# A change to a kernel

A Trainium2 kernel in raw Bass. Each change is traced through the code before it is run; then its result is given, and at the end why.

## The inputs

From the reference program:

~~~python
kernel_name = 'mk_recurrent_d2_jaxref_r8_7746d0'
~~~

The reference program's inputs, by name, type and shape:

~~~text
L0_attn_x: float32 [16, 256, 128]
L0_attn_Wq: float32 [128, 128]
L0_attn_bq: float32 [128]
L0_attn_Wk: float32 [128, 128]
L0_attn_bk: float32 [128]
L0_attn_Wv: float32 [128, 128]
L0_attn_bv: float32 [128]
L0_attn_Wo: float32 [128, 128]
L0_attn_bo: float32 [128]
L0_attn_rel_bias: float32 [16, 257]
L0_ffn_W1: float32 [8, 128, 512]
L0_ffn_b1: float32 [8, 512]
L0_ffn_W2: float32 [8, 512, 128]
L0_ffn_b2: float32 [8, 128]
L0_ffn_gate_W: float32 [128, 8]
L0_ffn_shared_W: float32 [128, 128]
L0_ffn_shared_b: float32 [128]
L0_ffn_gamma: float32 [128]
L0_ffn_beta: float32 [128]
L1_attn_norm_weight: float32 [128]
L1_attn_w_qkv: float32 [384, 128]
L1_attn_temperature: float32 [8, 1, 1]
L1_attn_w_out: float32 [128, 128]
L1_ffn_rW1: float32 [128, 256]
L1_ffn_rb1: float32 [256]
L1_ffn_rW2: float32 [256, 4]
L1_ffn_rb2: float32 [4]
L1_ffn_We1: float32 [4, 128, 512]
L1_ffn_be1: float32 [4, 512]
L1_ffn_We2: float32 [4, 512, 128]
L1_ffn_be2: float32 [4, 128]
~~~

## The kernel

This version passes the check below. Parts that the changes do not touch are left out, as marked.

~~~python
import concourse.bass as bass
from concourse import mybir
from contextlib import ExitStack
NB, S, D = 16, 256, 128
P = 128
T = NB * S // P
H0, DK = 16, 8
MAXREL = 128
NREL = 2 * MAXREL + 1
E0, E1, HID = 8, 4, 512
HC = HID // P
# ... lines 12 to 17 stand in the diff
TOK = NB * S
EROWS = 4
NOWHERE = 1e6
def tiles_for(experts):
    n = (TOK * TOPK - experts) // TS + experts
    return -(-n // NWB) * NWB
NJ0, NJ1 = tiles_for(E0), tiles_for(E1)
# ... lines 25 to 28 left out
TERMS = sum(n for _, _, n in RUNS)
STK = (TERMS + 1) * DK
STORES = 2 * len(RUNS)
HALF = P // 2
BW = S + P
# ... lines 34 to 37 left out
QSCALE = float(DK) ** -0.5
OFF = -1e30
class Steps:
    def __init__(self, eng, sem):
        self.eng, self.sem, self.base, self.k, self.it, self.per = eng, sem, 0, 0, None, 0
    def did(self, ins):
        self.k += 1
        return ins.then_inc(self.sem, 1)
    def sync(self):
        at = self.base + self.k
        self.eng.wait_ge(self.sem, at if self.it is None else self.it * self.per + at)
# ... lines 49 to 56 left out
def staged(eng, stages):
    head = 2 * -(-max(lag for _, lag in stages) // 2)
# ... lines 59 to 64 left out
    with eng.Fori(0, (NB - head) // 2) as it:
        for v in range(2):
            for stage, lag in stages:
                at = head + v - lag
                stage(it * 2 + at, at % 2, it + at // 2)
    for i in range(NB, NB + max(lag for _, lag in stages)):
        peeled(i)
def some(ap, at, n):
    return ap[:, at:at + n] if isinstance(at, int) else ap[:, bass.ds(at, n)]
def one(ap, at):
    return ap[:, at, :] if isinstance(at, int) else ap[:, bass.ds(at, 1), :].rearrange("p o d -> p (o d)")
def over(ap, n):
    return bass.AP(tensor=ap.tensor, offset=ap.offset, ap=list(ap.ap) + [[0, n]])
def mid(ap, n):
    a = list(ap.ap)
    return bass.AP(tensor=ap.tensor, offset=ap.offset, ap=[a[0], [0, n]] + a[1:])
def build(nc, x, wpack, vectors, shb, relb, wcat0, wcat1, out):
    fp32, bf16, i32, u32 = mybir.dt.float32, mybir.dt.bfloat16, mybir.dt.int32, mybir.dt.uint32
    ALU, ACT, AX = mybir.AluOpType, mybir.ActivationFunctionType, mybir.AxisListType
    ext_dram = nc.dram_tensor("ext_dram", [2, H0, EXT], fp32, kind="Internal").ap()
# ... lines 85 to 87 left out
    ctx = ExitStack()
    with ctx:
        def sb(name, shape, dt=fp32):
            return ctx.enter_context(nc.sbuf_tensor(name, shape, dt))
        def sem(name):
            return ctx.enter_context(nc.semaphore(name))
# ... lines 94 to 102 left out
        biasT = sb("biasT", [P, H0, BW])
        biasA = sb("biasA", [P, H0, BW], bf16)
        packed = sb("packed", [P, WPACK])
        at = 0
        parts = []
        for n in PACK:
            parts.append(packed[:, at:at + n])
            at += n
# ... lines 111 to 117 left out
        ext_sb = sb("ext_sb", [H0, EXT])
        extr_sb = sb("extr_sb", [H0, EXT])
# ... lines 120 to 122 left out
        identb = sb("identb", [P, P], bf16)
# ... lines 124 to 153 left out
        work = sb("work", [P, 13312])
        def carve():
            at = [0]
            def take(n, dt=fp32):
                words = n if dt == fp32 else n // 2
                a = work[:, at[0]:at[0] + words]
                at[0] += words
                assert at[0] <= 13312, at
                return a if dt == fp32 else a.bitcast(dt)
# ... lines 163 to 180 stand in the diff
        wb = [take(WROW) for _ in range(NWB)]
        xg = [take(2 * XW).rearrange("p (s w) -> p s w", s=2) for _ in range(2)]
        hb = [take(HC * TS).rearrange("p (c s) -> p c s", c=HC) for _ in range(2)]
        yb = [take(2 * D).rearrange("p (s d) -> p s d", s=2) for _ in range(2)]
        yid = [take(2).bitcast(i32) for _ in range(NWB)]
        yw = [take(2) for _ in range(NWB)]
        take = carve()
        cc = [take(D) for _ in range(2)]
        uu = take(NB * D).rearrange("p (b o) -> p b o", b=NB)
        pr = [take(2 * D) for _ in range(2)]
        x2 = [take(2 * D).rearrange("p (j d) -> p j d", j=2) for _ in range(2)]
        x2T = [take(2 * P) for _ in range(2)]
        nsq = take(2 * NB).rearrange("p (b k) -> p b k", b=NB)
        rin = take(2 * NB).rearrange("p (b k) -> p b k", b=NB)
        nt1, nt2 = take(2 * NB), take(2 * NB)
        gk = [take(D) for _ in range(2)]
        gm = [take(D) for _ in range(2)]
        at1 = [take(D) for _ in range(2)]
        an = [take(D) for _ in range(2)]
        ms = [take(D) for _ in range(2)]
        ps_ = [take(D) for _ in range(2)]
# ... lines 202 to 215 stand in the diff
        block = ctx.enter_context(nc.Block())
        def phase_sems(phase, l, names):
            return {n: sem(f"{phase}{l}_{n}") for n in names}
        PRE = ["xs", "xs_saved", "T", "xT", "gs", "lg"]
        pre = [phase_sems("pre", 0, PRE + ["sh", "shg", "qkv", "qkf", "v", "split", "pieces", "stored0", "stored1"]),
               phase_sems("pre", 1, PRE + ["rh1", "rhs"])]
        ROU = ["lgx", "exped", "A", "cum", "routed", "scattered"]
# ... lines 223 to 228 left out
        s_out, s_x2 = sem("out_stored"), sem("x_back")
        A0 = phase_sems("attend", 0, ["init", "stk00", "stk01", "stk10", "stk11", "v_sb", "A", "Ared", "mT", "nmT", "M0", "M1", "B", "S", "E", "PV", "oTs",
                                      "To", "on", "Tn", "onT", "wo", "s", "s2"])
        A1 = phase_sems("attend", 1, ["x2", "C", "Cs", "U", "pr", "nn", "nns",
                            "x2b", "T", "x2T", "G", "gk", "GT", "gm", "mx", "exp", "rs", "an", "M", "Ms", "Pm", "Ps", "F", "s"])
# ... lines 234 to 236 left out
        def _(sp):
# ... lines 238 to 241 left out
            for dst, src in ((packed[:, :], wpack), (vec[:, :], vectors.partition_broadcast(P)),
                             (shb_sb[:, :], shb.unsqueeze(0))):
                sp.dma_start(dst, src).then_inc(s_w, 16)
# ... lines 245 to 248 left out
            sp.dma_start(strip, bass.AP(tensor=ext_dram.tensor, offset=0, ap=[[1, P], [EXT, H0], [1, BW]])
# ... lines 250 to 258 left out
            with sp.Fori(0, NB // 2) as it:
                for u in range(2):
                    b = it * 2 + u
                    sp.wait_ge(pre[0]["pieces"], b + 1)
                    for i in range(2):
                        r = 0
                        for qp, kp, n in RUNS:
                            dst = stk_dram[i, bass.ds(b * D, D), r:r + n, :]
                            src = pieces[u][:, kp:kp + n, S:2 * S] if i else bass.AP(
                                tensor=pieces[u].tensor, offset=pieces[u].offset + qp * 2 * S,
                                ap=[list(pieces[u].ap)[0], [0, n], [1, S]])
                            sp.dma_start(dst, src).then_inc(pre[0][f"stored{u}"], 16)
                            r += n
            sp.dma_start(biasT[:, :, :], bass.AP(tensor=ext_dram.tensor, offset=H0 * EXT, ap=[[1, P], [EXT, H0], [1, BW]])
# ... lines 273 to 279 stand in the diff
                    rows = slice(e * HALF, e * HALF + STK)
                    ts = slice(g * 4, g * 4 + 4)
                    def src(i):
# ... lines 283 to 289 stand in the diff
                    sp.dma_start(qst[u][e * HALF + STK - 1:e * HALF + STK, g * 4:g * 4 + 4, :],
                                 nmaxT[g][e:H0 // 2:2, :]).then_inc(A0[f"M{g}"], 16)
            for b in range(2):
                for g in range(2):
                    load_stacks(b, b, g)
            store_empty(0)
            place_maxima(0, 0, 0)
            with sp.Fori(0, NB // 2 - 1) as it:
# ... lines 298 to 307 stand in the diff
            place_maxima(NB - 1, 1, 1)
            store_empty(1)
            for l, nj in enumerate((NJ0, NJ1)):
                m = moe[l]
                xgv = xg_dram[l].rearrange("(j s p) w -> j p s w", s=2, p=P)
                wcat = (wcat0, wcat1)[l]
                def load(j, v):
# ... lines 315 to 317 left out
                    src = xgv[j] if isinstance(j, int) else xgv[bass.ds(j, 1)].rearrange("o p s w -> p (o s) w")
                    sp.dma_start(xg[u], src).then_inc(m[f"xg{u}"], 16)
                    sp.wait_ge(m["y"], j + 1)
                    at = widx[0:1, j:j + 1] if isinstance(j, int) else widx[0:1, bass.ds(j, 1)]
                    row = sp.value_load(at, min_val=0, max_val=((E0, E1)[l] - 1) * P)
                    sp.dma_start(wb[v], wcat[bass.ds(row, P), :]).then_inc(m[f"W{v}"], 16)
# ... lines 324 to 330 stand in the diff
                sp.wait_ge(m["stored0"], 16 * nj)
                sp.wait_ge(m["stored1"], 16 * nj)
                yv = yg_dram[l][0:TOPK * TOK, :].rearrange("(k t p) d -> p k t d", k=TOPK, p=P)
                for q in range(4):
                    for k in range(TOPK):
                        sp.dma_start(yy[:, k, q * 8:q * 8 + 8, :], yv[:, k, q * 8:q * 8 + 8, :]).then_inc(com[l][f"g{q}"], 16)
# ... lines 337 to 342 left out
        def _(pool):
# ... lines 344 to 376 left out
            g.tensor_copy(identb[:, :], ident[:, :]).then_inc(s_c, 1)
            def save(l):
                m = pre[l]
                with pool.Fori(0, NB // 2) as it:
                    for u in range(2):
                        b = it * 2 + u
                        pool.wait_ge(m["xs"], b + 1)
                        g.tensor_copy(xn_sb[l][:, bass.ds(b * 2, 2), 0:D], xs[u][:, :, :]).then_inc(m["xs_saved"], 1)
            def route_and_scatter(l):
# ... lines 386 to 388 left out
                for k in range(TOPK):
                    st.did(g.tensor_scalar(xn_sb[l][:, :, D], tokf[:, :], float(k * TOK), None, ALU.add))
                    st.link(g.tensor_copy(xn_sb[l][:, :, D + 1], wk[k][:, :]))
                    for t in range(T):
                        g.indirect_dma_start(
                            out=xg_dram[l], out_offset=bass.IndirectOffsetOnAxis(ap=sloti[k][:, t:t + 1].bitcast(u32), axis=0),
                            in_=xn_sb[l][:, t, :], in_offset=None).then_inc(rou[l]["scattered"], 16)
                    pool.wait_ge(rou[l]["scattered"], 16 * T * (k + 1))
            def store_outputs(l, nj):
                m = moe[l]
                with pool.Fori(0, nj // NWB) as it:
                    for v in range(NWB):
                        j, u = it * NWB + v, v % 2
                        outputs = pool.to_reg(j + 5)
                        pool.wait_ge(m["ids"], 3 + v)
                        pool.wait_ge(m["y"], outputs)
                        for s_ in range(2):
                            g.indirect_dma_start(
                                out=yg_dram[l], out_offset=bass.IndirectOffsetOnAxis(ap=yid[v][:, s_:s_ + 1].bitcast(u32), axis=0),
                                in_=yb[u][:, s_, :], in_offset=None).then_inc(m[f"stored{u}"], 16)
# ... lines 409 to 416 stand in the diff
            route_and_scatter(1)
            store_outputs(1, NJ1)
        @block.tensor
        def _(pe):
            mm, tr = nc.tensor.matmul, nc.tensor.transpose
            pe.wait_ge(s_c, 10)
            pe.wait_ge(s_w, 16 * NW)
            def pre_pe(l):
                m = pre[l]
                def transposes(b, u, turn):
                    pe.wait_ge(m["xs"], b + 1)
                    pe.wait_ge(m["xT"], b + 1)
                    tr(bank[u][:, 0:P], xs[u][:, 0, :], ident[:, :])
                    tr(bank[u][:, P:2 * P], xs[u][:, 1, :], ident[:, :]).then_inc(m["T"], 1)
                def project(b, u, turn):
                    pe.wait_ge(m["xT"], b + 3)
                    pe.wait_ge(m["qkf"], b + 1)
                    for i in range(2):
                        last = mm(bank[6 + u][:, i * S:(i + 1) * S], wqk_sb[:, i * D:(i + 1) * D], xT[u][:, :],
                                  start=True, stop=True)
                    last.then_inc(m["qkv"], 1)
# ... lines 438 to 440 left out
                    for j in range(2):
                        mm(bank[2 + u][:, S + j * D:S + (j + 1) * D], xT[u][:, j * P:(j + 1) * P], wv_sb[:, :],
                           start=True, stop=True)
                        mm(bank[2 + u][:, j * E0:(j + 1) * E0], xT[u][:, j * P:(j + 1) * P], gate_sb[:, :],
                           start=True, stop=True)
                        o = bank[4 + u][:, j * D:(j + 1) * D]
                        mm(o, xT[u][:, j * P:(j + 1) * P], shw_sb[:, :], start=True, stop=False)
                        last = mm(o, ones[0:1, :], shb_sb[:, :], start=False, stop=True)
                    last.then_inc(m["gs"], 1)
                def router_hidden(b, u, turn):
                    pe.wait_ge(m["xT"], b + 3)
                    pe.wait_ge(m["rhs"], b + 1)
                    for c in range(2):
                        last = mm(bank[4 + u][:, c * S:(c + 1) * S], rw1_sb[:, c * P:(c + 1) * P], xT[u][:, :],
                                  start=True, stop=True)
                    last.then_inc(m["rh1"], 1)
                def router_logits(b, u, turn):
                    pe.wait_ge(m["rhs"], b + 3)
                    pe.wait_ge(m["lg"], b + 1)
                    for j in range(2):
                        for c in range(2):
                            last = mm(bank[2 + u][:, j * E1:(j + 1) * E1], rh[u][:, c, j * P:(j + 1) * P],
                                      rw2_sb[:, c, :], start=(c == 0), stop=(c == 1))
                    last.then_inc(m["gs"], 1)
# ... lines 465 to 467 left out
                    staged(pe, [(transposes, 1), (router_hidden, 2), (router_logits, 3)])
            def route_pe(l, ne):
                pe.wait_ge(rou[l]["A"], 1)
                pe.wait_ge(pre[l]["lg"], 2 + NB)
                mm(bank[0][:, 0:T * ne], below[:, :], rt[3][:, 0:T * ne], start=True, stop=True)
                mm(bank[1][:, 0:T * ne], ones[:, :], rt[3][:, 0:T * ne], start=True, stop=True).then_inc(rou[l]["cum"], 1)
# ... lines 474 to 517 stand in the diff
                last.then_inc(a["To"], 1)
            def transpose_back(b):
                pe.wait_ge(a["on"], b * 2 + 2)
                for q in range(2):
                    last = tr(PX[:, q * P:(q + 1) * P], on[:, q, :], ident[:, :])
                last.then_inc(a["Tn"], 1)
            def project_out(b):
                pe.wait_ge(a["onT"], b + 1)
# ... lines 526 to 566 stand in the diff
            project_out(NB - 1)
            def experts(l, nj):
                m = moe[l]
                XT, HP, YP = bank[0:2], (bank[2:4], bank[4:6]), bank[6:8]
                def transposes(j, u, half):
                    pe.wait_ge(m[f"xg{u}"], half * 16 + 16)
                    pe.wait_ge(m["xT"], j + 1)
                    tr(XT[u][:, 0:P], xg[u][:, 0, 0:D], ident[:, :])
                    tr(XT[u][:, P:2 * P], xg[u][:, 1, 0:D], ident[:, :]).then_inc(m["T"], 1)
                def up(j, v, fourth):
# ... lines 577 to 580 left out
                    for c in range(HC):
                        last = mm(HP[u][c // 2][:, (c % 2) * TS:(c % 2 + 1) * TS], wb[v][:, c * P:(c + 1) * P], xT[u][:, :],
                                  start=True, stop=True)
                        if c % 2:
                            last.then_inc(m["up"], 1)
                def down(j, v):
# ... lines 587 to 589 left out
                    for s_ in range(2):
                        for c in range(HC):
                            last = mm(YP[u][:, s_ * D:(s_ + 1) * D], hb[u][:, c, s_ * P:(s_ + 1) * P],
                                      wb[v][:, HID + c * D:HID + (c + 1) * D], start=(c == 0), stop=(c == HC - 1))
                    last.then_inc(m["down"], 1)
# ... lines 595 to 616 left out
            a = A1
            pe.wait_ge(s_wf, 1)
            def gram(b, u, turn):
                pe.wait_ge(a["x2"], b + 1)
                pe.wait_ge(a["Cs"], b + 1)
                for j in range(2):
                    last = mm(bank[u][:, 0:D], x2[u][:, j, :], x2[u][:, j, :], start=(j == 0), stop=(j == 1))
                last.then_inc(a["C"], 1)
            def gram_times_weights(b, u, turn):
                pe.wait_ge(a["Cs"], b + 3)
                pe.wait_ge(a["pr"], b + 1)
                mm(bank[2 + u][:, 0:2 * D], cc[u], wqk1_sb[:, :], start=True, stop=True).then_inc(a["U"], 1)
            def norms(b, u, turn):
                pe.wait_ge(a["pr"], b + 3)
                pe.wait_ge(a["nns"], b + 1)
                for k in range(2):
                    last = mm(bank[4 + u][:, k:k + 1], pr[u][:, k * D:(k + 1) * D], ones[:, 0:1], start=True, stop=True)
                last.then_inc(a["nn"], 1)
            staged(pe, [(gram, 1), (gram_times_weights, 2), (norms, 3)])
            pe.wait_ge(a["nns"], NB + 2)
            def similarity(b, u, turn):
                pe.wait_ge(a["gk"], b + 1)
                mm(bank[2 + u][:, 0:D], wqk1_sb[:, D:2 * D], one(uu, b), start=True, stop=True).then_inc(a["G"], 1)
            def transpose_similarity(b, u, turn):
                pe.wait_ge(a["gk"], b + 3)
                pe.wait_ge(a["gm"], b + 1)
                tr(bank[4 + u][:, 0:P], gk[u], ident[:, :]).then_inc(a["GT"], 1)
            def weights_times_out(b, u, turn):
                pe.wait_ge(a["an"], b + 3)
                pe.wait_ge(a["Ms"], b + 1)
                mm(bank[6][:, 0:D], an[u], wo1_sb[:, :], start=True, stop=True).then_inc(a["M"], 1)
            def times_values(b, u, turn):
                pe.wait_ge(a["Ms"], b + 2)
                pe.wait_ge(a["Ps"], b + 1)
                mm(bank[1][:, 0:D], wv1_sb[:, :], ms[u], start=True, stop=True).then_inc(a["Pm"], 1)
            def transpose_rows(b, u, turn):
                pe.wait_ge(a["x2b"], b + 1)
                pe.wait_ge(a["x2T"], b + 2)
                tr(bank[0][:, 0:P], x2[u][:, 0, :], ident[:, :])
                tr(bank[0][:, P:2 * P], x2[u][:, 1, :], ident[:, :]).then_inc(a["T"], 1)
            def rows_times_all(b, u, turn):
# ... lines 658 to 660 left out
                for j in range(2):
                    last = mm(bank[7][:, j * D:(j + 1) * D], x2T[u][:, j * P:(j + 1) * P], ps_[u], start=True, stop=True)
                last.then_inc(a["F"], 1)
            staged(pe, [(similarity, 0), (transpose_similarity, 1), (weights_times_out, 3), (transpose_rows, 4),
                        (times_values, 4), (rows_times_all, 5)])
            experts(1, NJ1)
        @block.scalar
        def _(act):
            A = nc.scalar.activation
            act.sem_inc(pre[0]["xT"], 2)
# ... lines 671 to 678 stand in the diff
                act.sem_inc(A1[n], c)
            act.wait_ge(s_w, 16 * NW)
            A(et_c, temp_c, ACT.Exp).then_inc(s_act, 1)
            act.wait_ge(s_wf, 1)
            def pre_act(l):
                m = pre[l]
                def transposed(b, u, turn):
                    act.wait_ge(m["T"], b + 1)
                    act.wait_ge(m["gs"], b + 1)
                    A(xT[u][:, :], bank[u][:, 0:2 * P], ACT.Copy).then_inc(m["xT"], 1)
                def projected(b, u, turn):
                    act.wait_ge(m["qkv"], b + 1)
                    act.wait_ge(m["split"], b * 3 + 2)
                    A(qkf[u][:, 0:S], bank[6 + u][:, 0:S], ACT.Identity, scale=QSCALE, bias=bqs_c)
                    A(qkf[u][:, S:2 * S], bank[6 + u][:, S:2 * S], ACT.Identity, bias=bk_c).then_inc(m["qkf"], 1)
                    act.wait_ge(m["gs"], b + 3)
                    A(some(sh_sb, b * 2, 2), bank[4 + u][:, 0:2 * D].rearrange("p (j d) -> p j d", j=2), ACT.Copy
                      ).then_inc(m["sh"], 1)
                def hidden(b, u, turn):
                    act.wait_ge(m["rh1"], b + 3)
                    act.wait_ge(m["gs"], b + 1)
                    A(rh[u][:, 0, :], bank[4 + u][:, 0:S], ACT.Gelu, bias=rb1_sb[:, 0:1])
                    A(rh[u][:, 1, :], bank[4 + u][:, S:2 * S], ACT.Gelu, bias=rb1_sb[:, 1:2]).then_inc(m["rhs"], 1)
                if l == 0:
                    staged(act, [(transposed, 1), (projected, 2)])
                    act.wait_ge(s_strip, 16)
                    A(biasA[:, :, :], bass.AP(tensor=strip.tensor, offset=strip.offset + BW - 1,
                                              ap=[list(strip.ap)[0], [BW, H0], [-1, BW]]), ACT.Copy).then_inc(s_ba, 1)
                    act.wait_ge(m["sh"], NB + 2)
                    A(sh_sb, sh_sb, ACT.Gelu).then_inc(m["shg"], 1)
                else:
                    staged(act, [(hidden, 2)])
            def route_act(l, ne):
                act.wait_ge(rou[l]["lgx"], 1)
                A(rt[0][:, 0:T * ne], rt[0][:, 0:T * ne], ACT.Exp).then_inc(rou[l]["exped"], 1)
# ... lines 714 to 753 stand in the diff
            act.wait_ge(pre[0]["v"], NB + 2)
            fetch_values(0, 0)
            copy_maxima(0, 0)
            attend_act(0, 0, first=True)
            with act.Fori(0, NB // 2 - 1) as it:
                attend_act(it * 2 + 1, 1)
                attend_act(it * 2 + 2, 0)
            attend_act(NB - 1, 1, ahead=False)
            copy_group(NB - 1, 3)
            add_value_bias(NB - 1)
            def experts(l, nj):
                m = moe[l]
                with act.Fori(0, nj // NWB) as it:
                    for v in range(NWB):
# ... lines 768 to 770 left out
                        for c in range(HC):
# ... lines 772 to 774 left out
                            A(hb[u][:, c, :], bank[2 + 2 * u + c // 2][:, (c % 2) * TS:(c % 2 + 1) * TS], ACT.Gelu,
                              bias=wb[v][:, bc:bc + 1]).then_inc(m["gelu"], 1)
            def silus(l):
                for q in range(4):
                    act.wait_ge(com[l]["z"], q + 1)
                    A(yy[:, 0, q * 8:q * 8 + 8, :], yy[:, 0, q * 8:q * 8 + 8, :], ACT.Silu).then_inc(com[l]["silu"], 1)
            experts(0, NJ0)
            act.wait_ge(com[0]["stats"], 1)
            for t in range(8, T):
                ins = A(yy[:, 0, t, :], yy[:, 0, t, :], ACT.Identity, scale=rstd[:, t:t + 1], bias=var[:, t:t + 1])
# ... lines 785 to 789 left out
            a = A1
            def copy_gram(b, u, turn):
                act.wait_ge(a["C"], b + 3)
                act.wait_ge(a["U"], b + 1)
                A(cc[u], bank[u][:, 0:D], ACT.Copy).then_inc(a["Cs"], 1)
            staged(act, [(copy_gram, 1)])
            def exponents(b, u, turn):
                act.wait_ge(a["mx"], b + 1)
                act.wait_ge(a["an"], b + 1)
                A(at1[u], gm[u], ACT.Exp, bias=nm1[u], accum_out=sm1[u]).then_inc(a["exp"], 1)
            def copy_product(b, u, turn):
                act.wait_ge(a["M"], b + 3)
                act.wait_ge(a["Pm"], b + 1)
                A(ms[u], bank[6][:, 0:D], ACT.Copy).then_inc(a["Ms"], 1)
            def copy_rows(b, u, turn):
                act.wait_ge(a["T"], b + 3)
                act.wait_ge(a["F"], b + 1)
                A(x2T[u], bank[0][:, 0:2 * P], ACT.Copy).then_inc(a["x2T"], 1)
            def scale_product(b, u, turn):
                act.wait_ge(a["Pm"], b + 3)
                A(ps_[u], bank[1][:, 0:D], ACT.Copy, scale=nw_c).then_inc(a["Ps"], 1)
# ... lines 811 to 814 left out
        def _(dve):
            V = nc.vector
            st = Steps(dve, s_dve)
            for m in pre:
                dve.sem_inc(m["lg"], 2)
                dve.sem_inc(m["gs"], 2)
            dve.sem_inc(pre[0]["v"], 2)
            dve.sem_inc(pre[0]["split"], 6)
            for u in range(2):
# ... lines 824 to 831 stand in the diff
            for n, c in (("pr", 2), ("nns", 2), ("gk", 2), ("gm", 2), ("s", 1), ("U", 2), ("F", 2), ("C", 2), ("nn", 2),
                         ("GT", 2), ("exp", 2), ("M", 2), ("an", 2), ("Pm", 2), ("T", 2)):
                dve.sem_inc(A1[n], c)
            def rsqrt(y, v, t1, t2, shape_i=None):
                yi, vi = y.bitcast(i32), v.bitcast(i32)
                st.link(V.tensor_scalar(t1.bitcast(i32), vi, 1, None, ALU.logical_shift_right))
                st.link(V.tensor_scalar(yi, t1.bitcast(i32), -1.0, float(0x5f3759df), ALU.mult, ALU.add))
                for _ in range(3):
# ... lines 840 to 843 left out
            def take_stats(src, q):
                for t in range(q * 8, q * 8 + 8):
                    st.did(V.bn_stats(stats[:, t, :], src(t)))
# ... lines 847 to 859 left out
            def pre_dve(l, ne):
                m = pre[l]
                src = (x_sb, xres)[l]
                def normalise(b, u, turn):
                    if not isinstance(b, int) or b >= 2:
                        dve.wait_ge(m["T"], b - 1)
                        dve.wait_ge(m["xs_saved"], b - 1)
                    for j in range(2):
                        t = b * 2 + j
                        last = V.tensor_scalar(xs[u][:, j, :], one(src, t), some(mean, t, 1), some(rstd, t, 1),
                                               ALU.subtract, ALU.mult)
                    last.then_inc(m["xs"], 1)
                def transposed(b, u, turn):
# ... lines 873 to 875 left out
                def split(b, u, turn):
                    dve.wait_ge(m["qkf"], b + 3)
                    dve.wait_ge(m[f"stored{u}"], turn * (STORES * 16) + STORES * 16)
                    hi, mi, lo = (pieces[u][:, c, :] for c in range(3))
                    V.tensor_copy(hi, qkf[u]).then_inc(m["split"], 1)
                    dve.wait_ge(m["split"], b * 3 + 7)
                    V.tensor_tensor(qkr, qkf[u], hi, ALU.subtract).then_inc(m["split"], 1)
                    dve.wait_ge(m["split"], b * 3 + 8)
                    V.tensor_copy(mi, qkr).then_inc(m["split"], 1)
                    dve.wait_ge(m["split"], b * 3 + 9)
                    V.tensor_tensor(lo, qkr, mi, ALU.subtract).then_inc(m["pieces"], 1)
                def logits(b, u, turn):
# ... lines 888 to 900 left out
            def route(l, ne, nj, wcat_rows=P):
# ... lines 902 to 915 left out
                for k in range(TOPK):
                    src = logit if k == 0 else e1
# ... lines 918 to 923 left out
                    st.link(V.tensor_tensor(e2, src, over(tmpa[:, :], ne), ALU.is_equal))
# ... lines 925 to 929 left out
                V.tensor_tensor(rt[3][:, 0:n], hot[0][:, 0:n], hot[1][:, 0:n], ALU.add).then_inc(r["A"], 1)
# ... lines 931 to 944 left out
                first = et_(rt[1])[:, :, 0]
                cnt, tend, tmp, off = (e[:, 0:ne] for e in ecnt)
                st.link(V.tensor_tensor(cnt, et_(rt[0])[:, :, T - 1], first, ALU.subtract))
# ... lines 948 to 952 left out
                st.link(V.scalar_tensor_tensor(off, tmp, float(TS), first, ALU.mult, ALU.subtract))
# ... lines 954 to 966 left out
            V.tensor_copy(ext_sb[:, 0:lo], ext_sb[:, lo:lo + 1].broadcast_to([H0, lo])).then_inc(s_edge, 1)
            V.tensor_copy(ext_sb[:, hi:EXT], ext_sb[:, hi - 1:hi].broadcast_to([H0, EXT - hi])).then_inc(s_edge, 1)
            dve.wait_ge(s_edge, 2)
            es = ext_sb[:, :]
            V.tensor_copy(extr_sb[:, :], bass.AP(tensor=es.tensor, offset=es.offset + EXT - 1, ap=[list(es.ap)[0], [-1, EXT]])
# ... lines 972 to 978 left out
            V.tensor_scalar(wqk1_sb[:, :], wqk1_sb[:, :], nw_c, None, ALU.mult).then_inc(s_wf, 1)
            pre_dve(0, E0)
            dve.wait_ge(s_c, 10)
            dve.wait_ge(pre[0]["sh"], NB + 2)
            for i in (4, 5):
                V.memset(bank[i][:, :], 0.0).then_inc(A0["init"], 1)
# ... lines 985 to 1007 stand in the diff
                V.tensor_tensor(on[:, q, :].rearrange("p (h d) -> p h d", d=DK), o[:, :, 0:DK],
                                over(rden[:, q, :], DK), ALU.mult).then_inc(a["on"], 1)
            def keep_result(b):
                dve.wait_ge(a["wo"], b + 1)
                dst = s_sb[:, 2 * b:2 * b + 2, :] if isinstance(b, int) else s_sb[:, bass.ds(b * 2, 2), :]
# ... lines 1013 to 1028 stand in the diff
                attend_dve(it * 2 + 2)
            attend_dve(NB - 1, ahead=False)
            for q in range(2):
                normalise_outputs(NB - 1, q)
            keep_result(NB - 1)
            def experts(l, nj):
                m = moe[l]
                def copy_rows(j, v, half):
# ... lines 1037 to 1040 left out
                    if not isinstance(j, int) or j >= NWB:
                        dve.wait_ge(m[f"stored{u}"], half * 32 - 32)
                    V.tensor_tensor(yid[v], xg[u][:, :, D], spare[:, j * 2:j * 2 + 2] if isinstance(j, int) else
                                    spare[:, bass.ds(j * 2, 2)], ALU.min)
                    V.tensor_copy(yw[v], xg[u][:, :, D + 1]).then_inc(m["ids"], 1)
                def outputs(j, v, half):
                    u = v % 2
                    dve.wait_ge(m["down"], j + 3)
                    if not isinstance(j, int) or j >= 2:
# ... lines 1050 to 1093 left out
            for q in range(4):
                z, r_, s_ = (b_[:, q * 8:q * 8 + 8, :] for b_ in (yy[:, 0], xres, s_sb))
# ... lines 1096 to 1106 left out
            a = A1
# ... lines 1108 to 1110 left out
            def scale_rows(b, u, name, used):
                dve.wait_ge(a[used], b + 1)
                for j in range(2):
                    t = b * 2 + j
                    last = V.tensor_scalar(x2[u][:, j, :], one(xn1, t)[:, 0:D] if isinstance(t, int) else
                                           xn1[:, bass.ds(t, 1), 0:D].rearrange("p o d -> p (o d)"),
                                           some(rrms, t, 1), None, ALU.mult)
                last.then_inc(a[name], 1)
            def products(b, u, turn):
# ... lines 1120 to 1123 left out
            def keep_norms(b, u, turn):
                dve.wait_ge(a["nn"], b + 3)
                V.tensor_copy(one(nsq, b), bank[4 + u][:, 0:2]).then_inc(a["nns"], 1)
            staged(dve, [(lambda b, u, turn: scale_rows(b, u, "x2", "C"), 0), (products, 2), (keep_norms, 3)])
# ... lines 1128 to 1132 left out
            def inverse_norm(b, k):
                return rin[:, b, k:k + 1] if isinstance(b, int) else rin[:, bass.ds(b, 1), k]
            def scale_by_keys(b, u, turn):
# ... lines 1136 to 1138 left out
            def scale_by_queries(b, u, turn):
# ... lines 1140 to 1145 left out
            def normalise_weights(b, u, turn):
# ... lines 1147 to 1149 left out
                dve.wait_ge(a["M"], b + 1)
                V.tensor_scalar(an[u], at1[u], rs1[u], None, ALU.mult).then_inc(a["an"], 1)
            def keep_result1(b, u, turn):
# ... lines 1153 to 1155 left out
            staged(dve, [(scale_by_keys, 0), (scale_by_queries, 1), (normalise_weights, 2),
                         (lambda b, u, turn: scale_rows(b, u, "x2b", "T"), 3), (keep_result1, 5)])
# ... lines 1158 to 1160 left out
            for q in range(4):
                z, r_, s_ = (b_[:, q * 8:q * 8 + 8, :] for b_ in (yy[:, 0], xres, s_sb))
# ... lines 1163 to 1203 left out
~~~

## The check

Each version is built for the chip and then run in the instruction-level simulator with its race detector on. The run must end, and the outputs must be finite and agree with the reference within bounds. A version can fail by a data race, a semaphore race, a deadlock, NaN or inf, wrong values, a read of memory that it has not written, or a refusal by the build. The simulator fills memory that was never written with NaN and refuses most reads of bytes that still belong to an earlier tile.

## Change 1, to the kernel above

~~~diff
--- before.py
+++ after.py
@@ -12,6 +12,7 @@
 H1, DH1 = 8, 16
 TS = 256
 TOPK = 2
+NPAIR = H0 // 2
 NSC = 4
 NWB = 4
 XW = D + 2
@@ -163,18 +164,18 @@
             return take
         take = carve()
         qst = [take(H0 // 2 * S, bf16).rearrange("p (t s) -> p t s", s=S) for _ in range(2)]
-        kst = [take(H0 * S, bf16).rearrange("p (t e s) -> p t e s", e=2, s=S) for _ in range(2)]
+        kst = [take(H0 // 2 * S, bf16).rearrange("p (t s) -> p t s", s=S) for _ in range(2)]
+        last_scores = take(4 * S)
+        oT = take(4 * S).rearrange("p (g s) -> p g s", g=4)
         strip = work[:, 0:H0 * BW].rearrange("p (h u) -> p h u", h=H0)
         vaug = [take(2 * H0 * (DK + 1)).rearrange("p (k h c) -> p k h c", k=2, h=H0) for _ in range(2)]
         nmax = take(2 * H0, bf16).rearrange("p (q h) -> p q h", q=2)
         nmaxT = [take(S, bf16) for _ in range(2)]
-        scores = [take(2 * S) for _ in range(NSC)]
-        probs = [take(2 * S) for _ in range(NSC)]
-        oT = take(4 * S).rearrange("p (g s) -> p g s", g=4)
+        scores = [take(4 * S) for _ in range(NSC - 1)] + [last_scores]
         on = take(2 * D).rearrange("p (q d) -> p q d", q=2)
         onT = take(2 * P)
         rden = take(2 * H0).rearrange("p (q h) -> p q h", q=2)
-        qkf, qkr = scores[0:2], scores[2]
+        qkf, qkr = [s[:, 0:2 * S] for s in scores[0:2]], scores[2][:, 0:2 * S]
         pieces = [yyf[:, TOK + u * 3 * S:TOK + (u + 1) * 3 * S].bitcast(bf16).rearrange("p (c s) -> p c s", c=3)
                   for u in range(2)]
         take = carve()
@@ -202,14 +203,15 @@
         nm1 = [take(1) for _ in range(2)]
         sm1 = [take(1) for _ in range(2)]
         rs1 = [take(1) for _ in range(2)]
-        bank = [ctx.enter_context(nc.psum_tensor(f"bank{i}", [P, 512], fp32)) for i in range(8)]
+        wide = [ctx.enter_context(nc.psum_tensor(f"wide{i}", [P, 1024], fp32)) for i in range(4)]
+        bank = [wide[i // 2][:, i % 2 * 512:(i % 2 + 1) * 512] for i in range(8)]
         bq_c, bk_c, bv_c, nw_c, temp_c = (cols[:, i:i + 1] for i in range(5))
         bqs_c, et_c = (more[:, i:i + 1] for i in range(2))
         s_x = [sem(f"x{q}_loaded") for q in range(4)]
         s_w, s_wf = sem("weights_loaded"), sem("weights_folded")
         s_c, s_cc = sem("constants_made"), sem("constant_steps")
         s_relb, s_edge, s_extd, s_strip = sem("relb_loaded"), sem("edges_filled"), sem("ext_stored"), sem("strip_loaded")
-        s_bt, s_ba, s_stk0 = sem("biasT_loaded"), sem("biasA_made"), sem("stacks_zeroed")
+        s_bt, s_ba = sem("biasT_loaded"), sem("biasA_made")
         s_zero, s_fill = sem("zero_made"), sem("last_rows_stored")
         s_xgz = [sem(f"xg{l}_emptied") for l in range(2)]
         s_dve, s_pool, s_act = sem("dve_steps"), sem("pool_steps"), sem("act_steps")
@@ -273,7 +275,7 @@
                          ).then_inc(s_bt, 16)
             for u in range(2):
                 sp.wait_ge(pre[0][f"stored{u}"], (NB // 2 + 1) * STORES * 16)
-            sp.wait_ge(s_stk0, 1)
+            sp.wait_ge(s_ba, 1)
             sp.wait_ge(s_fill, 32)
             def load_stacks(b, u, g):
                 for e in range(2):
@@ -283,7 +285,7 @@
                         heads = stk_dram[i, b * D:b * D + D] if isinstance(b, int) else stk_dram[i, bass.ds(b * D, D)]
                         return heads.rearrange("(t e d) r s -> (d r) t e s", e=2, d=DK)[:, ts, e, :]
                     sp.dma_start(qst[u][rows, ts, :], src(0)).then_inc(A0[f"stk{u}{g}"], 16)
-                    sp.dma_start(kst[u][rows, ts, e, :], src(1)).then_inc(A0[f"stk{u}{g}"], 16)
+                    sp.dma_start(kst[u][rows, ts, :], src(1)).then_inc(A0[f"stk{u}{g}"], 16)
             def place_maxima(n, u, g):
                 sp.wait_ge(A0["nmT"], n * 2 + (g + 1))
                 for e in range(2):
@@ -298,10 +300,10 @@
                 for u in range(2):
                     b = it * 2 + u
                     place_maxima(b, u, 1)
-                    sp.wait_ge(A0["B"], b * 16 + (32 + 8))
+                    sp.wait_ge(A0["B"], b * NPAIR + NPAIR // 2)
                     load_stacks(b + 2, u, 0)
                     place_maxima(b + 1, 1 - u, 0)
-                    sp.wait_ge(A0["B"], b * 16 + (32 + 16))
+                    sp.wait_ge(A0["B"], b * NPAIR + NPAIR)
                     load_stacks(b + 2, u, 1)
             place_maxima(NB - 2, 0, 1)
             place_maxima(NB - 1, 1, 0)
@@ -324,7 +326,7 @@
                 sp.wait_ge(rou[l]["scattered"], 16 * TOPK * T)
                 if l == 0:
                     sp.dma_start(xres, xv).then_inc(s_x2, 16)
-                sp.wait_ge((A0, A1)[l]["s"], NB + (2, 1)[l])
+                sp.wait_ge((A0, A1)[l]["s"], NB + 1)
                 with sp.Fori(0, nj // NWB) as it:
                     for v in range(NWB):
                         load(it * NWB + v, v)
@@ -409,8 +411,6 @@
             for u in range(2):
                 g.memset(vaug[u], 1.0).then_inc(A0["init"], 1)
             save(0)
-            pool.wait_ge(s_ba, 1)
-            g.memset(work[:, 0:H0 * BW], 0.0).then_inc(s_stk0, 1)
             route_and_scatter(0)
             store_outputs(0, NJ0)
             save(1)
@@ -474,44 +474,58 @@
             pre_pe(0)
             route_pe(0, E0)
             a = A0
-            PA, PB, PO, PX, PY = bank[0:2], bank[2:4], bank[4:6], bank[6], bank[7]
-            PXh = PX[:, :].bitcast(bf16)
-            def max_scores(n, u, pair, i):
-                t, qt = i // 2, i % 2
-                o = PA[i % 2]
-                if i % 8 == 0:
-                    pe.wait_ge(a[f"stk{u}{i // 8}"], pair * 64 + 64)
-                pe.wait_ge(a["Ared"], n * 16 + (i + 1))
-                mm(o[:, :], qst[u][:, t, qt * P:(qt + 1) * P], kst[u][:, t, :, :], start=True, stop=False)
-                v = P * (1 - qt)
-                mm(o[:, :], identb[:, :], biasA[:, 2 * t:2 * t + 2, v:v + S], start=False, stop=True).then_inc(a["A"], 1)
+            PA, PB, PO, PM, PX, PY = wide[0], wide[1], bank[4], bank[5], bank[6], bank[7]
+            PMh = PM.bitcast(bf16)
+            def pair_rows(e):
+                return slice(e * HALF, e * HALF + STK)
+            def max_scores(n, u, turn, t):
+                if t % 4 == 0:
+                    pe.wait_ge(a[f"stk{u}{t // 4}"], turn * 64 + 64)
+                if not isinstance(n, int) or n or t:
+                    pe.wait_ge(a["Ared"], n * NPAIR + t)
+                for e in range(2):
+                    b_ = biasA[:, 2 * t + e, :]
+                    mm(PA[:, e * 2 * S:(e + 1) * 2 * S], identb[:, :],
+                       bass.AP(tensor=b_.tensor, offset=b_.offset, ap=[list(b_.ap)[0], [P, 2], [1, S]]),
+                       start=True, stop=False)
+                for c in range(2):
+                    qt = 1 - c
+                    for e in range(2):
+                        last = mm(PA[:, (2 * e + c) * S:(2 * e + c + 1) * S], qst[u][pair_rows(e), t, qt * P:(qt + 1) * P],
+                                  kst[u][pair_rows(e), t, :], start=False, stop=c == 1)
+                last.then_inc(a["A"], 1)
             def transpose_maxima(n, g):
-                pe.wait_ge(a["Ared"], n * 16 + (8 * g + 10))
+                pe.wait_ge(a["Ared"], n * NPAIR + (4 * g + 4))
+                if not isinstance(n, int) or n or g:
+                    pe.wait_ge(a["nmT"], n * 2 + g)
                 for q in range(2):
-                    last = tr(PXh[0:H0 // 2, q * P:(q + 1) * P], nmax[:, q, 8 * g:8 * g + 8], identb[:, :])
+                    last = tr(PMh[0:H0 // 2, q * P:(q + 1) * P], nmax[:, 1 - q, 8 * g:8 * g + 8], identb[:, :])
                 last.then_inc(a["mT"], 1)
-            def exp_scores(b, u, h):
-                o = PB[h % 2]
-                if h % 8 == 0:
-                    pe.wait_ge(a[f"M{h // 8}"], b * 32 + 32)
-                pe.wait_ge(a["S"], b * 16 + (h + 1))
+            def exp_scores(b, u, t):
+                if t % 4 == 0:
+                    pe.wait_ge(a[f"M{t // 4}"], b * 32 + 32)
+                if not isinstance(b, int) or b or t:
+                    pe.wait_ge(a["S"], b * NPAIR + t)
                 for k in range(2):
-                    last = mm(o[:, k * S:(k + 1) * S], kst[u][:, h // 2, h % 2, k * P:(k + 1) * P], qst[u][:, h // 2, :],
-                              start=True, stop=True)
+                    for e in range(2):
+                        last = mm(PB[:, (2 * e + k) * S:(2 * e + k + 1) * S], kst[u][pair_rows(e), t, k * P:(k + 1) * P],
+                                  qst[u][pair_rows(e), t, :], start=True, stop=True)
                 last.then_inc(a["B"], 1)
-            def weigh_values(b, u, h):
-                gr, i = h // 4, h % 4
-                pe.wait_ge(a["E"], b * 16 + (h + 1 + NSC))
-                if h == 0:
+            def weigh_values(b, u, gr):
+                pe.wait_ge(a["E"], b * NPAIR + (2 * gr + 2))
+                if gr == 0:
                     pe.wait_ge(a["v_sb"], b + 1)
-                if i == 0:
-                    pe.wait_ge(a["oTs"], b * 4 + (gr + 1))
+                if not isinstance(b, int) or b or gr:
+                    pe.wait_ge(a["oTs"], b * 4 + gr)
                 for k in range(2):
-                    last = mm(PO[gr % 2][32 * i:32 * i + DK + 1, 0:S], vaug[u][:, k, h, :], probs[h % NSC][:, k * S:(k + 1) * S],
-                              start=(k == 0), stop=(k == 1))
+                    for i in range(4):
+                        sc = scores[(2 * gr + i // 2) % NSC]
+                        at = (2 * (i % 2) + k) * S
+                        last = mm(PO[32 * i:32 * i + DK + 1, 0:S], vaug[u][:, k, 4 * gr + i, :], sc[:, at:at + S],
+                                  start=(k == 0), stop=(k == 1))
                 last.then_inc(a["PV"], 1)
             def transpose_outputs(b, q):
-                pe.wait_ge(a["oTs"], b * 4 + 6)
+                pe.wait_ge(a["oTs"], b * 4 + 4)
                 pe.wait_ge(a["s"], b + 1)
                 for gr in range(4):
                     last = tr(bank[6 + q][:, gr * P:(gr + 1) * P], oT[:, gr, q * P:(q + 1) * P], ident[:, :])
@@ -526,41 +540,37 @@
                 for q in range(2):
                     last = mm(PY[:, q * D:(q + 1) * D], onT[:, q * P:(q + 1) * P], wo_sb[:, :], start=True, stop=True)
                 last.then_inc(a["wo"], 1)
-            def attend(b, u, pair, first=False, ahead=True):
-                for h in range(H0):
-                    exp_scores(b, u, h)
+            def attend(b, u, turn, first=False, ahead=True):
+                for t in range(NPAIR):
+                    exp_scores(b, u, t)
                     if ahead:
-                        max_scores(b + 1, 1 - u, pair, h)
-                    if h > 1:
-                        weigh_values(b, u, h - 2)
-                    elif not first:
-                        weigh_values(b - 1, 1 - u, H0 - 2 + h)
-                    if h == 1:
+                        max_scores(b + 1, 1 - u, turn, t)
+                    if t == 0 and not first:
+                        weigh_values(b - 1, 1 - u, 3)
+                    elif t in (2, 4, 6):
+                        weigh_values(b, u, t // 2 - 1)
+                    if t == 0:
                         transpose_maxima(b, 1)
-                    elif h in (5, 6) and not first:
-                        pe.wait_ge(a["nmT"], b * 2 + 2)
-                        transpose_outputs(b - 1, h - 5)
-                    elif h == 8 and not first:
+                    elif t in (2, 3) and not first:
+                        transpose_outputs(b - 1, t - 2)
+                    elif t == 5 and not first:
                         transpose_back(b - 1)
-                    elif h == 12 and not first:
+                    elif t == 7 and not first:
                         project_out(b - 1)
-                    elif h == 10 and ahead:
-                        if not first:
-                            pe.wait_ge(a["onT"], b)
+                    if t == 5 and ahead:
                         transpose_maxima(b + 1, 0)
             pe.wait_ge(s_ba, 1)
             pe.wait_ge(a["init"], 4)
             pe.wait_ge(rou[0]["routed"], 1)
-            for i in range(H0):
-                max_scores(0, 0, 0, i)
+            for t in range(NPAIR):
+                max_scores(0, 0, 0, t)
             transpose_maxima(0, 0)
             attend(0, 0, 0, first=True)
             with pe.Fori(0, NB // 2 - 1) as it:
                 attend(it * 2 + 1, 1, it + 1)
                 attend(it * 2 + 2, 0, it + 1)
             attend(NB - 1, 1, 0, ahead=False)
-            for h in (H0 - 2, H0 - 1):
-                weigh_values(NB - 1, 1, h)
+            weigh_values(NB - 1, 1, 3)
             for q in range(2):
                 transpose_outputs(NB - 1, q)
             transpose_back(NB - 1)
@@ -671,8 +681,6 @@
             act.sem_inc(pre[0]["sh"], 2)
             act.sem_inc(pre[0]["qkf"], 2)
             act.sem_inc(pre[1]["rhs"], 2)
-            for n, c in (("E", NSC), ("oTs", 2)):
-                act.sem_inc(A0[n], c)
             for m in moe:
                 act.sem_inc(m["gelu"], 8)
             for n, c in (("Cs", 2), ("x2T", 2), ("Ms", 1), ("Ps", 1)):
@@ -714,40 +722,40 @@
             pre_act(0)
             route_act(0, E0)
             a = A0
-            PO, PX = bank[4:6], bank[6]
+            PO, PM, PX = bank[4], bank[5], bank[6]
             def fetch_values(n, u):
-                act.wait_ge(a["PV"], n * 16 + 16)
+                if not isinstance(n, int) or n >= 2:
+                    act.wait_ge(a["PV"], n * 4 - 4)
                 src = vall[:, 2 * n:2 * n + 2, :] if isinstance(n, int) else vall[:, bass.ds(n * 2, 2), :]
                 A(vaug[u][:, :, :, 0:DK], src.rearrange("p k (h d) -> p k h d", d=DK), ACT.Copy).then_inc(a["v_sb"], 1)
             def copy_maxima(n, g):
-                act.wait_ge(a["mT"], n * 2 + (g + 3))
+                act.wait_ge(a["mT"], n * 2 + (g + 1))
                 if not isinstance(n, int) or n:
                     act.wait_ge(a[f"M{g}"], n * 32)
-                A(nmaxT[g][0:H0 // 2, :], PX[:, :].bitcast(bf16)[0:H0 // 2, 0:S], ACT.Copy).then_inc(a["nmT"], 1)
+                A(nmaxT[g][0:H0 // 2, :], PM.bitcast(bf16)[0:H0 // 2, 0:S], ACT.Copy).then_inc(a["nmT"], 1)
             def copy_group(b, gr, first=False):
-                act.wait_ge(a["PV"], b * 16 + (4 * gr + 36))
+                act.wait_ge(a["PV"], b * 4 + (gr + 1))
                 if not first:
-                    act.wait_ge(a["To"], b * 2)
-                A(oT[:, gr, :], PO[gr % 2][:, 0:S], ACT.Copy).then_inc(a["oTs"], 1)
+                    act.wait_ge(a["To"], b * 2 + 2)
+                A(oT[:, gr, :], PO[:, 0:S], ACT.Copy).then_inc(a["oTs"], 1)
             def add_value_bias(b):
                 act.wait_ge(a["Tn"], b + 1)
                 A(onT, PX[:, 0:2 * P], ACT.Identity, bias=bv_c).then_inc(a["onT"], 1)
             def attend_act(b, u, first=False, ahead=True):
-                for h in range(H0):
-                    act.wait_ge(a["S"], b * 16 + (h + 3))
-                    act.wait_ge(a["PV"], b * 16 + (h + 33 - NSC))
-                    A(probs[h % NSC], scores[h % NSC], ACT.Exp).then_inc(a["E"], 1)
-                    if h == 2:
+                for t in range(NPAIR):
+                    act.wait_ge(a["S"], b * NPAIR + (t + 1))
+                    A(scores[t % NSC], scores[t % NSC], ACT.Exp).then_inc(a["E"], 1)
+                    if t == 0 and not first:
+                        copy_group(b - 1, 3)
+                    elif t == 1:
                         copy_maxima(b, 1)
-                    elif h == 3 and not first:
-                        copy_group(b - 1, 3)
-                    elif h == 4 and ahead:
+                    elif t == 2 and ahead:
                         fetch_values(b + 1, 1 - u)
-                    elif h % 4 == 3 and h > 3:
-                        copy_group(b, h // 4 - 1, first)
-                    elif h == 9 and not first:
+                    elif t in (3, 5, 7):
+                        copy_group(b, t // 2 - 1, first)
+                    elif t == 6 and not first:
                         add_value_bias(b - 1)
-                    elif h == 12 and ahead:
+                    if t == 6 and ahead:
                         copy_maxima(b + 1, 0)
             act.wait_ge(s_c, 10)
             act.wait_ge(a["init"], 4)
@@ -824,8 +832,8 @@
                 dve.sem_inc(pre[0][f"stored{u}"], STORES * 16)
             dve.sem_inc(pre[1]["rh1"], 2)
             dve.sem_inc(pre[1]["xT"], 2)
-            for n, c in (("s", 2), ("Ared", 2), ("S", 2), ("B", 32), ("PV", 32), ("mT", 2)):
-                dve.sem_inc(A0[n], c)
+            dve.sem_inc(A0["s"], 1)
+            dve.sem_inc(A0["To"], 2)
             for m in moe:
                 for n, c in (("xT", 2), ("y", 4), ("ids", 2), ("T", 2), ("up", 4), ("down", 2)):
                     dve.sem_inc(m[n], c)
@@ -985,23 +993,25 @@
             route(0, E0, NJ0)
             a = A0
             dve.wait_ge(s_bt, 16)
-            def reduce_maxima(n, i):
-                t, qt = i // 2, i % 2
-                dve.wait_ge(a["A"], n * 16 + (i + 1))
-                if i % 8 == 0:
-                    dve.wait_ge(a["mT"], n * 2 + (i // 8 + 1))
-                V.tensor_reduce(nmax[:, qt, 2 * t:2 * t + 2], bank[i % 2][:, :].rearrange("p (h k) -> p h k", h=2),
+            def reduce_maxima(n, t):
+                dve.wait_ge(a["A"], n * NPAIR + (t + 1))
+                if t % 4 == 0 and (not isinstance(n, int) or n):
+                    dve.wait_ge(a["mT"], n * 2 + (t // 4 - 1))
+                V.tensor_reduce(nmax[:, :, 2 * t:2 * t + 2].rearrange("p c e -> p e c"),
+                                wide[0][:, :].rearrange("p (e c k) -> p e c k", e=2, c=2),
                                 AX.X, ALU.max, negate=True).then_inc(a["Ared"], 1)
-            def add_bias(b, h):
-                dve.wait_ge(a["B"], b * 16 + (h + 33))
-                dve.wait_ge(a["E"], b * 16 + (h + 1))
-                bt = biasT[:, h, :]
-                V.tensor_tensor(scores[h % NSC].rearrange("p (j q) -> p j q", j=2),
-                                bank[2 + h % 2][:, :].rearrange("p (j q) -> p j q", j=2),
-                                bass.AP(tensor=bt.tensor, offset=bt.offset + S - 1, ap=[list(bt.ap)[0], [P, 2], [-1, S]]),
+            def add_bias(b, t):
+                dve.wait_ge(a["B"], b * NPAIR + (t + 1))
+                if not isinstance(b, int) or b or t >= NSC:
+                    dve.wait_ge(a["PV"], b * 4 + (t // 2 - 1))
+                bt = biasT[:, 2 * t, :]
+                V.tensor_tensor(scores[t % NSC].rearrange("p (e j q) -> p e j q", e=2, j=2),
+                                wide[1][:, :].rearrange("p (e j q) -> p e j q", e=2, j=2),
+                                bass.AP(tensor=bt.tensor, offset=bt.offset + S - 1,
+                                        ap=[list(bt.ap)[0], [BW, 2], [P, 2], [-1, S]]),
                                 ALU.add).then_inc(a["S"], 1)
             def normalise_outputs(b, q):
-                dve.wait_ge(a["To"], b * 2 + (q + 1))
+                dve.wait_ge(a["To"], b * 2 + (q + 3))
                 o = bank[6 + q][:, :].rearrange("p (h c) -> p h c", c=32)
                 V.reciprocal(rden[:, q, :], o[:, :, DK]).then_inc(a["s2"], 1)
                 dve.wait_ge(a["s2"], b * 2 + (q + 1))
@@ -1013,16 +1023,16 @@
                 V.tensor_tensor(dst, bank[7][:, 0:2 * D].rearrange("p (q d) -> p q d", q=2), mid(bo_bc[:, :], 2),
                                 ALU.add).then_inc(a["s"], 1)
             def attend_dve(b, first=False, ahead=True):
-                for h in range(H0):
-                    add_bias(b, h)
+                for t in range(NPAIR):
+                    add_bias(b, t)
                     if ahead:
-                        reduce_maxima(b + 1, h)
-                    if h in (6, 7) and not first:
-                        normalise_outputs(b - 1, h - 6)
-                    elif h == 13 and not first:
+                        reduce_maxima(b + 1, t)
+                    if t in (3, 4) and not first:
+                        normalise_outputs(b - 1, t - 3)
+                    elif t == 7 and not first:
                         keep_result(b - 1)
-            for i in range(H0):
-                reduce_maxima(0, i)
+            for t in range(NPAIR):
+                reduce_maxima(0, t)
             attend_dve(0, first=True)
             with dve.Fori(0, NB // 2 - 1) as it:
                 attend_dve(it * 2 + 1)
~~~

### Trace

1. Hunks in order.
 - NPAIR = 8.
 - Carve: `kst` becomes [P, 8, 256]; `last_scores` and `oT` move forward; four 1024-wide `scores`; `probs` gone; `qkf`/`qkr` become slices.
 - PSUM: four `wide` tensors of 1024 fp32, with `bank` as slices.
 - `s_stk0` and Pool's zeroing removed; SP waits `s_ba`.
 - SP: `kst` loads and the `B` counts change; `s` wait becomes NB+1.
 - PE: pair-wise `max_scores` and `exp_scores`, `weigh_values` by group of four heads; maxima move to bank 5.
 - ACT: pair-wise loop, in-place Exp, no seeds for `E`/`oTs`.
 - DVE: seeds become `s` 1 and `To` 2; pair-wise reduce and add.

2. Carve in words. `qst` 2×1024 gives 2048; `kst` 2×1024 gives 4096; `last_scores` 5120; `oT` 6144. `strip` is 16×384 = 6144, so it covers exactly these. `vaug` adds 576, `nmax` 16, `nmaxT` 256 (6992), three `scores` 3072 (10064), `on`, `onT`, `rden` reach 10608, under 13312. `qkf` and `qkr` sit at 6992 and up, clear of `strip`.

3. Can anything overwrite `strip` before the `biasA` copy has read it? The stack loads follow `sp.wait_ge(s_ba, 1)`, incremented by that copy. `scores[3]` is first written after `B`, and `oT` after `PV`, both from PE work behind `pe.wait_ge(s_ba, 1)`. Closed.

4. The removed memset zeroed `kst`'s off-diagonal blocks and gap rows. Does any matmul still read them? Both operands are now `[pair_rows(e), ...]`, rows e*64 to e*64+STK. `load_stacks` writes the same `rows`, whose source has d×r = STK rows, the last row included. No unwritten row is read.

5. Partitions 0 and 64 are two row tiles, which the Trainium skill's PSUM page says must not write one bank together. In `max_scores` the output is `(2*e+c)*S`: columns 0–511 for e=0, 512–1023 for e=1, so bank 0 and bank 1. In `exp_scores`, `(2*e+k)*S` gives banks 2 and 3. Each row tile keeps its own bank. The bias matmuls use all rows, so each shares rows with the tile that follows in its bank.

6. Written bits: the bias matmul starts over the whole 512-column bank, then each half accumulates once with start=False. `exp_scores` never accumulates. `weigh_values` interleaves four groups in bank 4, k outer, at partitions 0, 32, 64, 96, nine rows each. The skill's PSUM page says groups in different quadrants are independent, so a start for i=1 does not clear i=0. Partitions 9–31 of each quadrant hold the zero memset, so the full `PO[:, 0:S]` read is of written data.

7. Indices. c=0 holds qt=1; bias offset c*128 equals the old `P*(1-qt)`. The reduce writes `nmax[:, c, 2t+e]`; the transpose reads `nmax[:, 1 - q, ...]`, so query tile q is right. In `weigh_values`, head 4gr+i lies in pair 2gr+i//2, e=i%2, offset (2e+k)*256, matching the (e j q) layout. The bias AP starts at head 2t with [BW,2] for e, giving bias[2t+e][255+128j-q], as before. It has three free dimensions, which fits three-dimensional operand patterns with partitions counted apart. DVE reads two banks in one instruction; the skill's advanced page allows it.

8. PA and PB are single now.
 - `max_scores(n,t)` waits `Ared` ≥ 8n+t, the count after the previous reduce. For n=1, t=0 this is 8.
 - `exp_scores` waits `S` ≥ 8b+t likewise.
 - Only the first of each skips, and `routed` precedes it.
 - `A` and `B` sit on the last matmul; the skill says matmuls complete in order.

9. Is `scores[t%4]` overwritten while read? `add_bias` waits `PV` ≥ 4b+t//2-1. At b=0, t=4 this is 1, group 0, which read slots 0 and 1. At b=1, t=0 it is 3 (slots 0, 1 of pairs 4, 5); at t=2 it is 4. `PV` follows `E`, so in-place Exp is also finished. At b=15, t=6 it is 62, group 1 of that batch. Correct.

10. `PO`: `weigh_values` waits `oTs` ≥ 4b+gr, all earlier groups copied. `oT`: `copy_group` waits `To` ≥ 2b+2 with seed 2, so both transposes of b-1. For `copy_group(0,3)` 2 is met by the seed, and PE cannot increment earlier because it needs `oTs` ≥ 4. `normalise_outputs` waits 2b+q+3, consistent. `s` starts at 1: `transpose_outputs(b)` at b+1 means result b-1 is kept, and SP's NB+1 = 17 means all sixteen.

11. Maxima in bank 5: `transpose_maxima(n,g)` waits `Ared` ≥ 8n+4g+4 and `nmT` ≥ 2n+g; `copy_maxima` waits `mT` ≥ 2n+g+1. `reduce_maxima` at n=1, t=0 waits `mT` ≥ 1, and at t=4, 2: the columns to be overwritten have been transposed. `fetch_values(2)` waits `PV` ≥ 4, batch 0 finished.

12. Stack reuse: SP waits `B` ≥ 8b+4 before group 0 of b+2, and 8b+8 before group 1. Group 0 covers pairs 0–3. PE waits `turn*64+64`: four DMAs of 16 per load. Batch 2 has turn 1, needing 128. Batch 15 has turn 7, needing 512 from eight loads. Agrees.

13. Is there a cycle? Middle batch b.
 - ACT t=3 `copy_group(b,0)` needs both transposes of b-1, at PE t=2,3; they need `copy_group(b-1,3)` from ACT t=0.
 - PE t=4 `weigh_values(b,1)` needs that copy, and DVE `add_bias(b,6)` needs its `PV`, later.
 - PE t=5 `transpose_back` needs DVE normalisations at t=3,4.
 - ACT t=6 adds the bias; PE t=7 projects; DVE t=7 keeps.
 - `M1` for exp t=4 comes from `mT` at PE t=0 and ACT t=1.
 - `M0` for b+1 comes from PE t=5 and ACT t=6.

 No edge points backwards. The last batch skips `ahead` work and finishes with explicit calls.

14. Banks 6 and 7: `transpose_back` waits `on` ≥ 2b+2, so DVE has read both. The next `transpose_outputs` waits `s`, which follows `wo`, `onT` and `Tn`. The readers in `store_empty` and other omitted lines are not judged.

15. No fault was found. The riskiest access is the row-tiled score matmuls into adjacent banks, closed by `PA[:, (2 * e + c) * S:(2 * e + c + 1) * S]`, which gives each tile a bank. The next is the reuse of `scores`, closed by the `PV` wait in `add_bias`. The forecast is that it will pass; the remaining doubt lies in the omitted lines and builder checks.

Verdict before the run: it passes the check (chance of passing: 82 in 100).

### Result

The version passed the check. It also gave the right result on a Trainium2 chip.

## Why change 1 passed

A near version failed with a data race:

~~~text
RaceCondition: Single-core race (core 0)
WRITE(work) without proper synchronization with prior op WRITE(work) which is Pool instruction #29, but this WRITE is only synchronized with Pool instructions through #4. The current op is SDMA packets on HWDGE queue of SP (qSPDynamicHW) engines 0,1,2,3,4,5,6,7,8,9,10,11,12,13,14,15 (#10 on engine 0).
Prior Instruction I-669 :  PL Memset out=[dt.float32@work_set+4096:[[13312, 128], [1, 288]]] mode=Const constant=1065353216  update:S[attend0_init]++1
[cut]
~~~

From that version to this one:

~~~diff
--- before.py
+++ after.py
@@ -166,10 +166,11 @@
         qst = [take(H0 // 2 * S, bf16).rearrange("p (t s) -> p t s", s=S) for _ in range(2)]
         kst = [take(H0 // 2 * S, bf16).rearrange("p (t s) -> p t s", s=S) for _ in range(2)]
+        last_scores = take(4 * S)
+        oT = take(4 * S).rearrange("p (g s) -> p g s", g=4)
         strip = work[:, 0:H0 * BW].rearrange("p (h u) -> p h u", h=H0)
         vaug = [take(2 * H0 * (DK + 1)).rearrange("p (k h c) -> p k h c", k=2, h=H0) for _ in range(2)]
         nmax = take(2 * H0, bf16).rearrange("p (q h) -> p q h", q=2)
         nmaxT = [take(S, bf16) for _ in range(2)]
-        scores = [take(4 * S) for _ in range(NSC)]
-        oT = take(4 * S).rearrange("p (g s) -> p g s", g=4)
+        scores = [take(4 * S) for _ in range(NSC - 1)] + [last_scores]
         on = take(2 * D).rearrange("p (q d) -> p q d", q=2)
         onT = take(2 * P)
~~~

The easiest break is the layout of `work`. `strip` is an alias of its first `H0 * BW` = 6144 words. The strip load issued from SP lands there, while Pool sets `vaug` to 1.0 with no printed wait between the two. The old `kst` took 4096 words after `qst`'s 2048, so `vaug` began at 6144. The new `kst` takes 2048, which alone would put `vaug` at 4096, inside `strip`. What keeps it right is placing `last_scores` (1024) and `oT` (1024) before `vaug`, which puts `vaug` back at 6144.

The near version had these two later. Its message shows that: a Pool Memset at `work_set+4096`, 288 words per partition (`2 * H0 * (DK + 1)` = 288), constant 1065353216 (1.0), updating `attend0_init`. That is `g.memset(vaug[u], 1.0)`, first buffer. The other party is an SP DMA, likely the `strip` load, since the printed part of the message does not name its operand. In that version `qkf` would also have begun at 4944, inside `strip`; the printed part of the message does not report it.

`last_scores` and `oT` may lie under `strip`, because PE waits `s_ba` before the work that leads to their first writes. The rule comes from the code's offsets and the message: two writers of the same SBUF bytes on different engines, here Pool and an SP DMA, need an ordering wait, or, as for these fp32 buffers of `work`, separate bytes.

The trace in hindsight. The forecast was right. Step 2 decided it: `qst`, `kst`, `last_scores` and `oT` sum to 6144, so `strip` covers exactly these, which puts `vaug` past it. The trace did not name Pool's `vaug` memset as the writer kept out; step 3 asked only who might overwrite `strip` before the copy, and step 15 ranked the score banks and `scores` reuse as riskiest. Step 14 left omitted readers unjudged, and the pass settles that doubt for the check; the chip gave the right result as well.

To carry over. When a buffer in a hand-carved region shrinks, recompute the offsets of all later buffers and check each early writer against any alias laid over the region's start, here a DMA destination.
